# A change to a kernel

A Trainium2 kernel in raw Bass. Each change is traced through the code before it is run; then its result is given, and at the end why.

## The inputs

From the reference program:

~~~python
kernel_name = 'mk_adaln_d1_jaxref_r4_50fd78'
~~~

The reference program's inputs, by name, type and shape:

~~~text
L0_attn_x: float32 [8, 1024, 256]
L0_attn_W_q: float32 [256, 256]
L0_attn_W_k: float32 [256, 256]
L0_attn_W_v: float32 [256, 256]
L0_attn_W_o: float32 [256, 256]
L0_attn_W_down_kv: float32 [256, 64]
L0_attn_W_up_k: float32 [64, 256]
L0_attn_W_up_v: float32 [64, 256]
L0_ffn_w_gate: float32 [704, 256]
L0_ffn_w_up: float32 [704, 256]
L0_ffn_w_down: float32 [256, 704]
L0_c: float32 [8, 256]
L0_wmod: float32 [256, 1536]
~~~

## The kernel

This version passes the check below. Parts that the changes do not touch are left out, as marked.

~~~python
from contextlib import ExitStack
import concourse.bass as bass
from concourse import mybir
F32 = mybir.dt.float32
BF16 = mybir.dt.bfloat16
U32 = mybir.dt.uint32
ALU = mybir.AluOpType
ACT = mybir.ActivationFunctionType
AX = mybir.AxisListType
P = 128
B, S, D = 8, 1024, 256
H, HD, DL = 16, 16, 64
FF = 704
FP4_BLOCK = 16
EPS = 1e-5
DC = D // P
TILES = S // P
HALF = 512
UH = 4
UNITS = H // UH
TERMS = 6
KROWS = TERMS * HD
Q_TERMS = (0, 0, 1, 1, 0, 2)
K_TERMS = (0, 1, 0, 1, 2, 0)
Q_LOW, Q_UP, K_LOW, K_UP = range(4)
VW = 32
ROWS = KROWS + 3
TOEPLITZ = 2 * S - P
QUANT_STEPS = 10
MAGIC_ROOT = (2.0 ** 22 / 6.0) ** 0.5
MAGIC_BASE = 2.0 ** 24 / 3.0
IC = -(-FF // P)
# ... lines 33 to 38 stand in the diff
    st = ctx.enter_context(ExitStack())
    def sb(name, shape, dt):
        return st.enter_context(nc.sbuf_tensor(name, shape, dt))
    def sem(name):
        return st.enter_context(nc.semaphore(name))
    c_cols = sb("c_cols", [P, DC, B], F32)
    wmod_lo = sb("wmod_lo", [P, DC, 2 * D], F32)
    wk = sb("wk", [P, DC, D], F32)
    wv = sb("wv", [P, DC, D], F32)
    wkv = sb("wkv", [P, DC, D], F32)
    wkv_t = sb("wkv_t", [P, DC, D], F32)
    wd = sb("wd", [P, DC, DL], F32)
    mod_ps = st.enter_context(nc.psum_tensor("mod_ps", [P, HALF], F32))
    turn_ps = st.enter_context(nc.psum_tensor("turn_ps", [P, HALF], F32))
    down_ps = st.enter_context(nc.psum_tensor("down_ps", [P, HALF], F32))
# ... lines 54 to 76 left out
    def _(pe):
# ... lines 78 to 91 left out
        for r in range(DC):
            for k in range(DC):
                mm = pe.matmul(down_ps[:, r * DL:(r + 1) * DL], wkv_t[:, k, r * P:(r + 1) * P], wd[:, k, :],
# ... lines 95 to 97 left out
    def _(dve):
        dve.wait_ge(weights_in, 16 * 8)
        nc.vector.tensor_tensor(wkv[:], wk[:], wv[:], ALU.add).then_inc(wkv_sum, 1)
# ... lines 101 to 103 left out
        nc.vector.tensor_scalar(keep["mod_cols"][:, n:2 * n], mod_ps[:, n:2 * n], 1.0, None,
                                ALU.add).then_inc(setup_done, 1)
# ... lines 106 to 108 left out
        nc.vector.tensor_copy(keep["wkvd"][:].rearrange("p k n -> p (k n)"),
                              down_ps[:, 0:DC * DL]).then_inc(setup_done, 1)
        nc.vector.tensor_scalar(keep["wq_s"][:], keep["wq"][:], float(D) ** -0.5, None, ALU.mult).then_inc(setup_done, 1)
        dve.wait_ge(setup_done, 4)
    st.close()
def project_stage(nc, ctx, t, keep):
    st = ctx.enter_context(ExitStack())
    TH = HALF // P
    BLOCKS = 8
    RING = 8
    def sb(name, shape, dt):
        return st.enter_context(nc.sbuf_tensor(name, shape, dt))
    def sem(name):
        return st.enter_context(nc.semaphore(name))
# ... lines 123 to 131 left out
    rows = sb("rows", [P, 2, S], F32)
    full = sb("full", [P, RING, HALF], F32)
    rest = sb("rest", [P, RING, HALF], F32)
    parts = sb("parts", [P, RING, 3, HALF], BF16)
    v_out = [sb(f"v_out{i}", [P, TH, H, VW], F32) for i in range(2)]
    xt_ps = st.enter_context(nc.psum_tensor("xt_ps", [P, DC, HALF], F32))
    q_ps = st.enter_context(nc.psum_tensor("q_ps", [P, DC, HALF], F32))
    lat_ps = st.enter_context(nc.psum_tensor("lat_ps", [P, HALF], F32))
    v_ps = st.enter_context(nc.psum_tensor("v_ps", [P, HALF], F32))
    k_ps = st.enter_context(nc.psum_tensor("k_ps", [P, DC, HALF], F32))
    rows_loaded, v_preset, toeplitz_loaded = sem("rows_loaded"), sem("v_preset"), sem("toeplitz_loaded")
    x_loaded = [sem(f"x_loaded{i}") for i in range(2)]
    stats_done, aggr_done, var_ready, rstd_ready, xhat_ready = (
        sem("stats_done"), sem("aggr_done"), sem("var_ready"), sem("rstd_ready"), sem("xhat_ready"))
# ... lines 146 to 158 left out
    def _(sp):
        sp.dma_start(rows[:], t["decay_rows"]).then_inc(rows_loaded, 16)
# ... lines 161 to 199 left out
    def _(dve):
# ... lines 201 to 203 left out
        dve.wait_ge(rows_loaded, 16)
        def statistics(b, hf):
# ... lines 206 to 210 left out
            dve.wait_ge(rows_loaded, 16)
# ... lines 212 to 215 left out
            nc.vector.tensor_scalar(var_eps[:], mean_var[:, :, 1], EPS, None, ALU.add).then_inc(var_ready, 1)
        def normalise(b, hf):
            h = 2 * b + hf
            dve.wait_ge(rstd_ready, h + 1)
            for i in range(TH):
                op = nc.vector.tensor_scalar(xhat[hf][:, i, :], x_in[hf][:, i, :], mean_var[:, i, 0:1],
                                             rstd[:, i:i + 1], ALU.subtract, ALU.mult)
# ... lines 223 to 225 left out
        def splits(b, hf):
            h = 2 * b + hf
            def scaled(n):
# ... lines 229 to 231 left out
                op = nc.vector.tensor_tensor(full[:, n % RING, :], source[:, chunk, :],
                                             rows[:, version ^ tensor, hf * HALF:(hf + 1) * HALF], ALU.mult)
# ... lines 234 to 237 left out
            def without_high(n):
                dve.wait_ge(high_ready, BLOCKS * h + n + 1)
                nc.vector.tensor_tensor(rest[:, n % RING, :], full[:, n % RING, :], parts[:, n % RING, 0, :],
                                        ALU.subtract).then_inc(rest_ready, 1)
            for n in range(BLOCKS + 1):
                if n < BLOCKS:
                    scaled(n)
# ... lines 245 to 260 left out
    def _(pool):
# ... lines 262 to 265 left out
        for i in range(2):
            nc.gpsimd.memset(v_out[i][:, :, :, HD:HD + 1], 1.0).then_inc(v_preset, 1)
        pool.wait_ge(v_preset, 5)
        def inverse_std(h):
            pool.wait_ge(var_ready, h + 1)
            nc.gpsimd.tensor_tensor(rstd[:], var_eps[:], minus_half[:], ALU.pow).then_inc(rstd_ready, 1)
# ... lines 272 to 336 left out
    def _(act):
# ... lines 338 to 355 left out
        def copy_latent(b, hf):
            h = 2 * b + hf
            act.wait_ge(lat_ready, h + 1)
            nc.scalar.activation(lat_t[hf][:], lat_ps[0:DL, :], ACT.Copy).then_inc(lat_copied, 1)
        def copy_v(b, hf):
            h = 2 * b + hf
            act.wait_ge(v_free[hf], 16 * UNITS * (b + 1))
            for i, bank in enumerate((v_ps, lat_ps)):
                act.wait_ge(v_ready, 2 * h + i + 1)
                nc.scalar.activation(
                    v_out[hf][:, 2 * i:2 * i + 2, :, 0:HD],
                    bank[:].rearrange("p (t h c) -> p t h c", t=2, h=H), ACT.Copy).then_inc(v_copied, 1)
            act.wait_ge(v_copied, 2 * (h + 1))
            act.sem_inc(lat_free, 1)
        def high(b, hf, n):
# ... lines 371 to 373 left out
            nc.scalar.activation(parts[:, n % RING, 0, :], full[:, n % RING, :], ACT.Copy).then_inc(high_ready, 1)
        def middle(b, hf, n):
            act.wait_ge(rest_ready, BLOCKS * (2 * b + hf) + n + 1)
            nc.scalar.activation(parts[:, n % RING, 1, :], rest[:, n % RING, :], ACT.Copy).then_inc(middle_ready, 1)
# ... lines 378 to 395 left out
def load_stack(sp, t, dst, terms, b, u, version, loaded):
    for n, part in enumerate(terms):
        sp.dma_start(dst[n * HD:(n + 1) * HD],
                     t["splits"][b, version, part, u * UH * HD:(u + 1) * UH * HD, :].rearrange(
                         "(h d) s -> d h s", d=HD)).then_inc(loaded, 16)
def attend_stage(nc, ctx, t, w):
    st = ctx.enter_context(ExitStack())
# ... lines 403 to 411 left out
    RING = 3
# ... lines 413 to 415 left out
    def sb(name, shape, dt):
        return st.enter_context(nc.sbuf_tensor(name, shape, dt))
    def sem(name):
        return st.enter_context(nc.semaphore(name))
# ... lines 420 to 438 left out
    max_ps = st.enter_context(nc.psum_tensor("max_ps", [P, 2, S], F32))
    score_ps = st.enter_context(nc.psum_tensor("score_ps", [P, RING, HALF], F32))
    pv_ps = st.enter_context(nc.psum_tensor("pv_ps", [P, HALF], F32))
# ... lines 442 to 493 left out
    def _(sp):
# ... lines 495 to 513 left out
        def load_shift(unit, hf):
# ... lines 515 to 517 left out
            sp.dma_start(shift[:, hf], t["max_whole"].rearrange("(h c) q -> h (c q)", c=TILES)[
                :, hf * HALF:(hf + 1) * HALF].unsqueeze(0).broadcast_to([P, UH, HALF])).then_inc(shift_loaded[hf], 16)
        def store_out(unit, hf):
            b, u, n = unit // UNITS, unit % UNITS, 2 * unit + hf
            queries = slice(hf * HALF, (hf + 1) * HALF)
            sp.wait_ge(out_copied, n + 1)
            for h in range(UH):
                sp.dma_start(t["attn_t"][b, u * UH + h, :, queries],
                             out_t[h * VW:h * VW + HD, n % OUTS, :]).then_inc(out_stored[n % OUTS], 16)
            sp.dma_start(t["sums"][b, u * UH:(u + 1) * UH, queries],
                         out_t[HD:P:VW, n % OUTS, :]).then_inc(out_stored[n % OUTS], 16)
# ... lines 529 to 556 left out
        full = FF // P
        for dst, src in ((w["wdn"][:], t["w_down"].rearrange("(k p) n -> p k n", p=P)),
                         (w["wgu"][:, 0:full, :], t["w_gate"][0:full * P, :].rearrange("(k p) n -> p k n", p=P)),
                         (w["wgu"][0:LAST_I, full, :], t["w_gate"][full * P:FF, :]),
                         (w["wgu"][LAST_I:P, full, :], t["w_up"][0:P - LAST_I, :]),
                         (w["wgu"][:, full + 1:GC, :], t["w_up"][P - LAST_I:FF, :].rearrange("(k p) n -> p k n", p=P))):
# ... lines 563 to 569 left out
    def _(pool):
# ... lines 571 to 576 left out
        def decay_diagonal(unit, g):
# ... lines 578 to 581 left out
            nc.gpsimd.tensor_tensor(diag[:, g % 2], diag[:, g % 2], diag_decay[:].unsqueeze(1).broadcast_to([P, UH, P]),
                                    ALU.mult).then_inc(diag_decayed, 1)
# ... lines 584 to 606 left out
    def _(pe):
# ... lines 608 to 630 left out
        def scores(b, u, g, h):
# ... lines 632 to 638 left out
            ks = slice(kb * P, (kb + 1) * P)
# ... lines 640 to 649 left out
        def diagonals(b, u, g):
            unit, kb = UNITS * b + u, g % TILES
            ks = slice(kb * P, (kb + 1) * P)
# ... lines 653 to 705 left out
    def _(act):
        def copy_out(unit, hf):
# ... lines 708 to 711 left out
            nc.scalar.activation(out_t[:, n % OUTS, :], pv_ps[:], ACT.Copy).then_inc(out_copied, 1)
# ... lines 713 to 722 left out
        def copy_diagonal(b, u, g):
# ... lines 724 to 727 left out
            nc.scalar.activation(diag[:, g % 2].rearrange("p h n -> p (h n)"), score_ps[:, at % RING, :],
                                 ACT.Copy).then_inc(ring_drained, 1)
        def copy_turned(unit):
# ... lines 731 to 736 left out
            nc.scalar.activation(max_turned[:], bank[0:3 * UH * TILES, 0:P // 2].bitcast(BF16),
                                 ACT.Copy).then_inc(max_turn_copied, 1)
            nc.scalar.activation(max_whole[:], bank[0:UH * TILES, P:2 * P], ACT.Copy).then_inc(max_turn_copied, 1)
# ... lines 740 to 774 left out
    def _(dve):
        nc.vector.tensor_copy(ident_bf[:], w["ident"][:]).then_inc(ident_ready, 1)
        dve.wait_ge(const_loaded, 16)
        def maxima(b, u, i):
# ... lines 779 to 782 left out
            nc.vector.tensor_tensor_reduce(unread[:, i % 2, :], max_ps[:, i % 2, :], toeplitz[:, at:at + S],
                                           1.0, -3.0e38, ALU.mult, ALU.max,
                                           row_max[:, u % 2, i:i + 1]).then_inc(maxima_done, 1)
        def split_maxima(b, u, part):
            unit, whole = UNITS * b + u, row_max[:, u % 2]
            if part == 0:
                dve.wait_ge(maxima_done, MAX_TILES * (unit + 1))
                nc.vector.tensor_copy(max_parts[:, 0, :], whole).then_inc(max_parts_ready, 1)
            elif part == 1:
# ... lines 792 to 801 left out
        def decay_diagonal(b, u, g):
            dve.wait_ge(ring_drained, ring_at["diagonal", UNITS * b + u, g] + 1)
            nc.vector.tensor_tensor(diag[:, g % 2], diag[:, g % 2], diag_decay[:].unsqueeze(1).broadcast_to([P, UH, P]),
                                    ALU.mult).then_inc(late_decayed, 1)
# ... lines 806 to 851 left out
def by_block(v):
    return v.unsqueeze(2).broadcast_to([P, v.shape[-1], FP4_BLOCK])
def quantise_step(nc, step, x, buf, scale_part):
    width = x.shape[-1]
    n = width // FP4_BLOCK
    amax, scale, inverse, lowered = (scale_part[:, i, 0:n] for i in range(4))
# ... lines 858 to 860 left out
    if step == 1:
        return nc.vector.tensor_scalar(scale, amax, 1.0 / 6.0, 1e-12, ALU.mult, ALU.max)
    if step == 2:
        return nc.vector.reciprocal(inverse, scale)
    if step == 3:
        return nc.vector.tensor_scalar(lowered, inverse, 1.0 - 2.0 ** -24, None, ALU.mult)
    if step == 4:
        return nc.vector.tensor_tensor(in_blocks(unit_x), in_blocks(x), by_block(lowered), ALU.mult)
    if step == 5:
        return nc.vector.tensor_scalar(magic.bitcast(U32), unit_x.bitcast(U32), 0x7F800000, None, ALU.bitwise_and)
    if step == 6:
        return nc.vector.tensor_scalar(magic, magic, 1.0, 1.5 * 2.0 ** 22, ALU.max, ALU.mult)
    if step == 7:
        return nc.vector.tensor_tensor(unit_x, unit_x, magic, ALU.add)
    if step == 8:
        return nc.vector.tensor_tensor(unit_x, unit_x, magic, ALU.subtract)
    return nc.vector.tensor_tensor(in_blocks(x), in_blocks(unit_x), by_block(scale), ALU.mult)
def scale_step(nc, step, x, unit_x, scale_part, floor):
    n = x.shape[-1] // FP4_BLOCK
    amax, scale, inverse = (scale_part[:, i, 0:n] for i in range(3))
    if step == 0:
        return nc.vector.tensor_reduce(amax, in_blocks(x), AX.X, ALU.max, apply_absolute_value=True)
    if step == 1:
        return nc.vector.scalar_tensor_tensor(scale, amax, 1.0 / 6.0, floor[:, 0:n], ALU.mult, ALU.max)
    if step == 2:
# ... lines 886 to 891 stand in the diff
        return st.enter_context(nc.sbuf_tensor(name, shape, dt))
    def sem(name):
        return st.enter_context(nc.semaphore(name))
    wmod_hi = w["wmod_hi"]
    mod = sb("mod", [B, 4, D], F32)
    sign = sb("sign", [B, 2, D], F32)
# ... lines 898 to 929 stand in the diff
            for k in range(DC):
                mm = pe.matmul(mod_ps[0:B, j, :], w["silu_c"][:, k, :],
                               wmod_hi[:, k, 2 * j:2 * j + 2, :].rearrange("p a n -> p (a n)"),
                               start=(k == 0), stop=(k == DC - 1))
        mm.then_inc(mod_ready, 1)
        n = 0
        for i in range(IC):
            r = P if i < IC - 1 else LAST_I
            if n >= 2:
                pe.wait_ge(w_copied, n - 1)
            for k in range(DC):
                mm = pe.transpose(turn_ps[0:r, n % 2, k * P:(k + 1) * P], wdn[:, k, i * P:i * P + r], w["ident"][:])
            mm.then_inc(w_turned, 1)
            n += 1
        for k, j0 in GU_GROUPS:
            pe.wait_ge(w_copied, n - 1)
            for j in range(j0, min(j0 + 4, GC)):
                mm = pe.transpose(turn_ps[:, n % 2, (j - j0) * P:(j - j0 + 1) * P], wgu[:, j, k * P:(k + 1) * P],
# ... lines 948 to 971 stand in the diff
            act.wait_ge(w_turned, n + 1)
            nc.scalar.activation(wd_t[0:r, i, :], turn_ps[0:r, n % 2, 0:D], ACT.Copy).then_inc(w_copied, 1)
            n += 1
        for k, j0 in GU_GROUPS:
            j1 = min(j0 + 4, GC)
            act.wait_ge(w_turned, n + 1)
# ... lines 978 to 987 stand in the diff
        nc.vector.tensor_copy(mod[:, 2, :], mod_ps[0:B, 1, 0:D]).then_inc(mod_step, 1)
        dve.wait_ge(mod_step, 1)
        nc.vector.tensor_scalar(sign[:], sign[:], -1.0, None, ALU.add).then_inc(mod_step, 1)
        nc.vector.tensor_scalar(mod[:, 3, :], mod_ps[0:B, 1, D:2 * D], -1.0, -1.0, ALU.mult, ALU.add).then_inc(mod_step, 1)
        dve.wait_ge(mod_step, 4)
# ... lines 993 to 1013 stand in the diff
    N = B * TILES
    NORM_ATTENTION = 0
    PROJECT = NORM = 1
    MODULATE = 2
    ROUND_INPUT = 3
    TURN_INPUT = 4
    GATE_UP = 5
    HIDDEN = 6
    TURN_HIDDEN = 7
    DOWN = STORE = 8
    assert DOWN == STORE <= TILES
    def sb(name, shape, dt):
# ... lines 1026 to 1035 stand in the diff
    mean_var = sb("mean_var2", [P, 2], F32)
    var_eps = sb("var_eps2", [P, 1], F32)
    minus_half = sb("minus_half2", [P, 1], F32)
    rstd = sb("rstd2", [P, 1], F32)
    centred = sb("centred", [P, D], F32)
    normed = sb("normed", [P, D], F32)
    floor = sb("floor", [P, FF // FP4_BLOCK], F32)
    magic_base = sb("magic_base", [P, 1], F32)
    scaled = sb("scaled", [P, D], F32)
    h2 = [sb(f"h2_{i}", [P, D], F32) for i in range(4)]
    silu = sb("silu", [P, FF], F32)
    hid = [sb(f"hid{i}", [P, FF], F32) for i in range(2)]
    hid_t = [sb(f"hid_t{i}", [P, IC, P], F32) for i in range(2)]
    hid_buf = [[sb(f"hid_buf{i}{n}", [P, FF], F32) for n in "um"] for i in range(2)]
    hid_scale = [sb(f"hid_scale{i}", [P, 3, FF // FP4_BLOCK], F32) for i in range(2)]
    h2_buf = [[sb(f"h2_buf{i}{n}", [P, D], F32) for n in "um"] for i in range(2)]
    h2_scale = [sb(f"h2_scale{i}", [P, 3, D // FP4_BLOCK], F32) for i in range(2)]
    y_out = [sb(f"y_out{i}", [P, D], F32) for i in range(2)]
    gu_ps = st.enter_context(nc.psum_tensor("gu_ps", [P, 3 * HALF], F32))
    turn_ps = st.enter_context(nc.psum_tensor("fturn_ps", [P, HALF], F32))
# ... lines 1056 to 1062 stand in the diff
    ln_step, var_ready, rstd_ready, normed_ready, scaled_ready, h2_ready = (
        sem("ln_step"), sem("var_ready2"), sem("rstd_ready2"), sem("normed_ready"), sem("scaled_ready"), sem("h2_ready"))
    h2_step, h2_done, h2_turned, gu_ready, silu_ready = (
        sem("h2_step"), sem("h2_done"), sem("h2_turned"), sem("gu_ready"), sem("silu_ready"))
    hid_ready, hid_step, hid_rounded, hid_done = sem("hid_ready"), sem("hid_step"), sem("hid_rounded"), sem("hid_done")
    centred_ready, h2_squared, h2_magic, hid_squared, hid_magic = (
# ... lines 1069 to 1074 stand in the diff
    block = st.enter_context(nc.Block())
    def tile_at(b, i, lag):
        b, i = b + (i - lag) // TILES, (i - lag) % TILES
        return None if isinstance(b, int) and not 0 <= b < B else (b, i)
    def run(iteration):
        for i in range(TILES):
            iteration(0, i)
        for b in range(1, B):
            for i in range(TILES):
                iteration(b, i)
        for i in range(max(DOWN, STORE)):
            iteration(B, i)
    @block.sync
    def _(sp):
        def load(b, i):
            n = TILES * b + i
# ... lines 1091 to 1126 stand in the diff
            pe.wait_ge(hid_done, TILES * b + i + 1)
            pe.wait_ge(hid_copied, 2 * (TILES * b + i))
            for c in range(IC):
                rows = P if c < IC - 1 else LAST_I
                mm = pe.transpose(hid_ps[0:rows, c * P:(c + 1) * P], hid[i % 2][:, c * P:c * P + rows], w["ident"][:])
            mm.then_inc(hid_turned, 1)
        def turn_input(b, i):
            n = TILES * b + i
            pe.wait_ge(h2_done, n + 1)
            pe.wait_ge(turned_copied, n)
            for k in range(DC):
                mm = pe.transpose(turn_ps[:, k * P:(k + 1) * P], h2[i % 4][:, k * P:(k + 1) * P],
                                  w["ident"][:])
# ... lines 1140 to 1149 left out
        def iteration(b, i):
            if tile_at(b, i, PROJECT):
                project(*tile_at(b, i, PROJECT))
            if tile_at(b, i, DOWN):
                down(*tile_at(b, i, DOWN))
            if tile_at(b, i, TURN_INPUT):
                turn_input(*tile_at(b, i, TURN_INPUT))
            if tile_at(b, i, TURN_HIDDEN):
                turn_hidden(*tile_at(b, i, TURN_HIDDEN))
            if tile_at(b, i, GATE_UP):
                gate_up(*tile_at(b, i, GATE_UP))
        run(iteration)
    @block.scalar
    def _(act):
        for i in range(2):
            act.sem_inc(y_free[i], 16)
        def copy_turned(b, i):
            act.wait_ge(h2_turned, TILES * b + i + 1)
            nc.scalar.activation(turned[i % 2][:].rearrange("p k n -> p (k n)"), turn_ps[:, 0:DC * P],
                                 ACT.Copy).then_inc(turned_copied, 1)
# ... lines 1170 to 1176 left out
        def normalise(b, i):
            n = TILES * b + i
            act.wait_ge(centred_ready, n + 1)
            act.wait_ge(rstd_ready, n + 1)
            if n > 0:
                act.wait_ge(scaled_ready, n)
            nc.scalar.activation(normed[:], centred[:], ACT.Copy, scale=rstd[:]).then_inc(normed_ready, 1)
        def input_magic(b, i):
            n = TILES * b + i
            unit_x, magic = h2_buf[i % 2]
            act.wait_ge(preset, 3)
# ... lines 1188 to 1203 left out
        def copy_hidden(b, i):
            n = TILES * b + i
            act.wait_ge(hid_turned, n + 1)
            full = IC - 1
            nc.scalar.activation(hid_t[i % 2][:, 0:full, :].rearrange("p c n -> p (c n)"),
                                 hid_ps[:, 0:full * P], ACT.Copy).then_inc(hid_copied, 1)
            nc.scalar.activation(hid_t[i % 2][0:LAST_I, full, :], hid_ps[0:LAST_I, full * P:(full + 1) * P],
                                 ACT.Copy).then_inc(hid_copied, 1)
# ... lines 1212 to 1214 left out
        def iteration(b, i):
            if tile_at(b, i, MODULATE):
                normalise(*tile_at(b, i, MODULATE))
            if tile_at(b, i, TURN_INPUT):
                copy_turned(*tile_at(b, i, TURN_INPUT))
            if tile_at(b, i, ROUND_INPUT):
                input_magic(*tile_at(b, i, ROUND_INPUT))
            if tile_at(b, i, HIDDEN):
                hidden_magic(*tile_at(b, i, HIDDEN))
            if tile_at(b, i, TURN_HIDDEN):
                copy_hidden(*tile_at(b, i, TURN_HIDDEN))
            if tile_at(b, i, NORM):
                centre(*tile_at(b, i, NORM))
            if tile_at(b, i, GATE_UP):
                silu_gate(*tile_at(b, i, GATE_UP))
            if tile_at(b, i, STORE):
                store(*tile_at(b, i, STORE))
        run(iteration)
        for i in range(2):
            act.wait_ge(y_free[i], 16 * (1 + N // 2))
    @block.gpsimd
    def _(pool):
        nc.gpsimd.memset(minus_half[:], -0.5).then_inc(preset, 1)
        pool.wait_ge(preset, 1)
        nc.gpsimd.memset(floor[:], 1e-12).then_inc(preset, 1)
# ... lines 1240 to 1245 stand in the diff
            if not (isinstance(b, int) and n < 2):
                pool.wait_ge(projected, n - 1)
            pool.wait_ge(tile_loaded[i % 4], count)
            nc.gpsimd.tensor_tensor(attn[i % 2][:], attn_in[i % 4][:], inverse_in[i % 4][:],
                                    ALU.mult).then_inc(attn_ready, 1)
        def inverse_std(b, i):
            pool.wait_ge(var_ready, TILES * b + i + 1)
            nc.gpsimd.tensor_tensor(rstd[:], var_eps[:], minus_half[:], ALU.pow).then_inc(rstd_ready, 1)
        def modulate(b, i):
            n = TILES * b + i
            count, turned_count = held(pool, n + 1), held(pool, n - 3)
            pool.wait_ge(preset, 1)
# ... lines 1258 to 1267 stand in the diff
            nc.gpsimd.tensor_tensor(in_blocks(h2[i % 4][:]), in_blocks(h2_buf[i % 2][0][:]),
                                    by_block(h2_scale[i % 2][:, 1, :]), ALU.mult).then_inc(h2_done, 1)
        def hidden_product(b, i):
            n = TILES * b + i
            unit_x, magic = hid_buf[i % 2]
            pool.wait_ge(hid_step, HID_STEPS * (n + 1))
            nc.gpsimd.tensor_tensor(unit_x[:], unit_x[:], magic[:], ALU.subtract).then_inc(hid_rounded, 1)
            pool.wait_ge(hid_rounded, n + 1)
# ... lines 1276 to 1287 stand in the diff
                hidden_product(*tile_at(b, i, HIDDEN))
        run(iteration)
    @block.vector
    def _(dve):
        dve.sem_inc(down_free, 1)
        def residual(b, i):
            n = TILES * b + i
            dve.wait_ge(projected, n + 1)
            nc.vector.tensor_tensor(x1[i][:], out_ps[:, 0:D], res_in[i % 4][:], ALU.add).then_inc(x1_ready, 1)
        def statistics(b, i, step):
            n = TILES * b + i
            if step == 0:
                dve.wait_ge(x1_ready, n + 1)
                nc.vector.bn_stats(stats[:], x1[i][:]).then_inc(ln_step, 1)
            elif step == 1:
                count = held(dve, 2 * n + 1)
                dve.wait_ge(preset, 3)
                if n > 0:
                    dve.wait_ge(centred_ready, n)
                dve.wait_ge(ln_step, count)
# ... lines 1308 to 1313 stand in the diff
            unit_x, magic = h2_buf[i % 2]
            if step == 0:
                dve.wait_ge(preset, 3)
                dve.wait_ge(h2_ready, n + 1)
                if n >= 2:
                    dve.wait_ge(h2_done, n - 1)
            else:
                dve.wait_ge(h2_step, H2_STEPS * n + step)
            if step < 4:
                op = scale_step(nc, step, h2[i % 4][:], unit_x[:], h2_scale[i % 2], floor)
            elif step == 4:
                dve.wait_ge(h2_magic, n + 1)
                op = nc.vector.tensor_tensor(unit_x[:], unit_x[:], magic[:], ALU.add)
# ... lines 1327 to 1329 left out
        def hidden(b, i):
# ... lines 1331 to 1334 left out
            nc.vector.tensor_tensor(hid[i % 2][:], gu_ps[:, FF:GU], silu[:], ALU.mult).then_inc(hid_ready, 1)
        def round_hidden(b, i, step):
            n = TILES * b + i
            unit_x, magic = hid_buf[i % 2]
            if step == 0:
                dve.wait_ge(hid_ready, n + 1)
            else:
                dve.wait_ge(hid_step, HID_STEPS * n + step)
            if step < 4:
                op = scale_step(nc, step, hid[i % 2][:], unit_x[:], hid_scale[i % 2], floor)
            else:
                dve.wait_ge(hid_magic, n + 1)
                op = nc.vector.tensor_tensor(unit_x[:], unit_x[:], magic[:], ALU.add)
            op.then_inc(hid_step, 1)
        def residual_out(b, i):
            n = TILES * b + i
# ... lines 1351 to 1356 stand in the diff
                hidden(*now_hidden)
            for step in range(4):
                if now_input:
                    round_input(*now_input, step)
                if now_hidden:
                    round_hidden(*now_hidden, step)
            if now_norm:
                residual(*now_norm)
                statistics(*now_norm, 0)
                statistics(*now_norm, 1)
            if now_input:
                round_input(*now_input, 4)
            if now_norm:
                statistics(*now_norm, 2)
            if now_input:
                round_input(*now_input, 5)
            if now_hidden:
# ... lines 1374 to 1379 stand in the diff
                 ident, decay_rows, toeplitz, diag_decay, out, stages="spaf"):
    t = {"x": x, "wq": wq, "wk": wk, "wv": wv, "wo": wo, "w_down_kv": w_down_kv, "w_up_k": w_up_k,
         "w_up_v": w_up_v, "w_gate": w_gate, "w_up": w_up, "w_down": w_down, "c": c, "wmod": wmod,
         "ident": ident, "decay_rows": decay_rows, "toeplitz": toeplitz,
         "diag_decay": diag_decay, "out": out}
    t["splits"] = nc.dram_tensor("splits", (B, 4, 3, D, S), BF16, kind="Internal").ap()
# ... lines 1386 to 1391 stand in the diff
        def sb(stack, name, shape, dt=F32):
            return stack.enter_context(nc.sbuf_tensor(name, shape, dt))
        w = {"ident": sb(ctx, "ident_sb", [P, P]), "silu_c": sb(ctx, "silu_c", [P, DC, B]),
             "wgu": sb(ctx, "wgu", [P, GC, D]), "wdn": sb(ctx, "wdn", [P, DC, FF]),
             "wmod_hi": sb(ctx, "wmod_hi", [P, DC, 4, D])}
        with ExitStack() as middle:
            w["first_low"] = [sb(middle, n + "_low0", [P, UH, S], BF16) for n in "qk"]
            w["first_low_loaded"] = middle.enter_context(nc.semaphore("low_loaded0"))
            w["toeplitz"] = sb(middle, "toeplitz_sb", [P, TOEPLITZ])
            with ExitStack() as front:
                keep = dict(w)
                for name, shape in {"wq": [P, DC, D], "wq_s": [P, DC, D], "wup_k": [DL, D], "wup_v": [DL, D],
                                    "wkvd": [P, DC, DL], "mod_cols": [P, 2 * DC * B]}.items():
                    keep[name] = sb(front, name + "_sb", shape)
                if "s" in stages:
                    setup_stage(nc, ctx, t, keep)
                if "p" in stages:
                    project_stage(nc, ctx, t, keep)
# ... lines 1410 to 1418 stand in the diff
_INS = ["L0_attn_x", "L0_attn_W_q", "L0_attn_W_k", "L0_attn_W_v", "L0_attn_W_o", "L0_attn_W_down_kv",
        "L0_attn_W_up_k", "L0_attn_W_up_v", "L0_ffn_w_gate", "L0_ffn_w_up", "L0_ffn_w_down", "L0_c", "L0_wmod"]
def constants():
    import numpy as np
    decay = float(np.float32(0.01))
    centred = np.arange(S) - S / 2.0
    rows = np.exp(decay * np.stack([-centred, centred]))
    ahead = np.arange(TOEPLITZ)[None, :] - (S - P) - np.arange(P)[:, None]
    behind = np.arange(P)[:, None] - np.arange(P)[None, :]
    return {
        "ident": np.eye(P, dtype=np.float32),
        "decay_rows": np.ascontiguousarray(np.broadcast_to(rows.astype(np.float32), (P, 2, S))),
# ... lines 1431 to 1433 left out
def kernel(**inputs):
# ... lines 1435 to 1441 left out
    for name, a in named.items():
        arrays[f"in_{name}"] = a
        args.append(nc.dram_tensor(f"in_{name}", a.shape, _mybir.dt.from_np(a.dtype), kind="ExternalInput").ap())
    out = nc.dram_tensor("out_0", (B, S, D), F32, kind="ExternalOutput").ap()
# ... lines 1446 to 1448 left out
~~~

## The check

Each version is built for the chip and then run in the instruction-level simulator with its race detector on. The run must end, and the outputs must be finite and agree with the reference within bounds. A version can fail by a data race, a semaphore race, a deadlock, NaN or inf, wrong values, a read of memory that it has not written, or a refusal by the build. The simulator fills memory that was never written with NaN and refuses most reads of bytes that still belong to an earlier tile. The race detector takes semaphore waits and drains, with what follows from them, as order. Queue order serves between TensorE's matmuls and transposes, except in the row-tile case below; on another engine it does not order a compute instruction's write after an earlier compute instruction's read, whatever the distance. It also counts as data races, when nothing orders them, two engines on one PSUM bank and 32-partition quadrant, reads included; two matmuls from different row tiles of one tiling mode into one bank and quadrant; and two Pool instructions in which different Q7 cores both read or both write the same 16 partitions, the cores being counted from each operand's start partition. A wait on an engine's compute instruction covers its earlier compute instructions. Most reads of SBUF or PSUM bytes last written under another tensor's name are refused, padding included.

## Change 1, to the kernel above

~~~diff
--- before.py
+++ after.py
@@ -33,6 +33,7 @@
 LAST_I = FF - (IC - 1) * P
 GU = 2 * FF
 GC = GU // P
+READY = 4
 def held(eng, value):
     return value if isinstance(value, int) else eng.compute_val(value)
 def setup_stage(nc, ctx, t, keep):
@@ -886,6 +887,17 @@
         return nc.vector.reciprocal(inverse, scale)
     return nc.vector.scalar_tensor_tensor(in_blocks(unit_x), in_blocks(x), 1.0 - 2.0 ** -24, by_block(inverse),
                                           ALU.mult, ALU.mult)
+def load_attention(sp, t, w, b, i):
+    sp.dma_start(w["attn_in"][i % 4][:], t["attn_t"][b, :, :, i * P:(i + 1) * P].rearrange(
+        "(k h) d s -> (h d) k s", k=DC)).then_inc(w["tile_loaded"][i % 4], 16)
+def load_inverse(sp, t, w, b, i):
+    heads = H // DC
+    for k in range(DC):
+        sp.dma_start(w["inverse_in"][i % 4][:, k, :], t["inverse"][
+            b, k * heads:(k + 1) * heads, i * P:(i + 1) * P].unsqueeze(1).broadcast_to([heads, HD, P])
+                     ).then_inc(w["tile_loaded"][i % 4], 16)
+def load_residual(sp, t, w, b, i):
+    sp.dma_start(w["res_in"][i % 4][:], t["x"][b, i * P:(i + 1) * P, :]).then_inc(w["tile_loaded"][i % 4], 16)
 def feed_setup_stage(nc, ctx, t, w):
     st = ctx.enter_context(ExitStack())
     def sb(name, shape, dt):
@@ -898,32 +910,41 @@
     size = sb("size", [B, 2, D], F32)
     select = sb("select", [B, B, P], F32)
     wgu, wdn = w["wgu"], w["wdn"]
-    wd_t = sb("wd_t", [P, IC, D], F32)
-    wo = sb("wo", [P, DC, D], F32)
+    wd_t, wo = w["wd_t"], w["wo"]
     sums = sb("sums", [P, S], F32)
     inverse = sb("inverse", [P, S], F32)
-    row_ps = st.enter_context(nc.psum_tensor("row_ps", [P, 2, 2, HALF], F32))
+    row_ps = st.enter_context(nc.psum_tensor("row_ps", [P, 2, HALF], F32))
     mod_ps = st.enter_context(nc.psum_tensor("wmod_ps", [P, 2, HALF], F32))
     turn_ps = st.enter_context(nc.psum_tensor("wturn_ps", [P, 2, HALF], F32))
     wo_loaded = sem("wo_loaded")
     select_ready, mod_ready, mod_step, rows_ready, rows_copied = (
         sem("select_ready"), sem("mod_ready"), sem("mod_step"), sem("rows_ready"), sem("rows_copied"))
-    w_turned, w_copied, gated = sem("w_turned"), sem("w_copied"), sem("gated")
+    w_turned, w_copied, gated, padded = sem("w_turned"), sem("w_copied"), sem("gated"), sem("padded")
+    mod_stored = sem("mod_stored")
     sums_loaded, sums_inverted, inverse_stored = sem("sums_loaded"), sem("sums_inverted"), sem("inverse_stored")
     block = st.enter_context(nc.Block())
-    MOD_STEPS, SCALINGS = 6, 3
+    MOD_STEPS = 6
     GU_GROUPS = [(k, j) for k in range(DC) for j in range(0, GC, 4)]
     @block.sync
     def _(sp):
         sp.dma_start(sums[:], t["sums"].rearrange("b h s -> (b h) s")).then_inc(sums_loaded, 16)
         sp.dma_start(wo[:], t["wo"].rearrange("(k p) n -> p k n", p=P)).then_inc(wo_loaded, 16)
+        for i in range(READY):
+            load_attention(sp, t, w, 0, i)
+            load_residual(sp, t, w, 0, i)
         sp.wait_ge(sums_inverted, 1)
         sp.dma_start(t["inverse"].rearrange("b h s -> (b h) s"), inverse[:]).then_inc(inverse_stored, 16)
+        sp.wait_ge(mod_step, MOD_STEPS)
+        sp.dma_start(t["mod"], mod[:]).then_inc(mod_stored, 16)
         sp.wait_ge(inverse_stored, 16)
+        for i in range(READY):
+            load_inverse(sp, t, w, 0, i)
+        sp.wait_ge(mod_stored, 16)
     @block.gpsimd
     def _(pool):
         nc.gpsimd.tensor_copy(select[:], w["ident"][0:B, 0:B].unsqueeze(2).broadcast_to([B, B, P])
                               ).then_inc(select_ready, 1)
+        nc.gpsimd.memset(wd_t[LAST_I:P, IC - 1, :], 0.0).then_inc(padded, 1)
     @block.tensor
     def _(pe):
         for j in range(2):
@@ -948,24 +969,14 @@
                                   w["ident"][:])
             mm.then_inc(w_turned, 1)
             n += 1
-        def rows(b):
-            if b >= 2:
-                pe.wait_ge(gated, SCALINGS * (b - 1))
-                pe.wait_ge(rows_copied, b - 1)
-            for j in range(2):
-                mm = pe.matmul(row_ps[:, b % 2, j, :], select[:, b, :],
-                               mod[:, 2 * j:2 * j + 2, :].rearrange("p a n -> p (a n)"), start=True, stop=True)
-            mm.then_inc(rows_ready, 1)
         pe.wait_ge(mod_step, MOD_STEPS)
         pe.wait_ge(select_ready, 1)
-        for b in range(B):
-            rows(b)
+        for j in range(2):
+            mm = pe.matmul(row_ps[:, j, :], select[:, 0, :],
+                           mod[:, 2 * j:2 * j + 2, :].rearrange("p a n -> p (a n)"), start=True, stop=True)
+        mm.then_inc(rows_ready, 1)
     @block.scalar
     def _(act):
-        def copy_rows(b):
-            act.wait_ge(rows_ready, b + 1)
-            nc.scalar.activation(w["rows"][:, b].rearrange("p a n -> p (a n)"), row_ps[:, b % 2, 1, :],
-                                 ACT.Copy).then_inc(rows_copied, 1)
         n = 0
         for i in range(IC):
             r = P if i < IC - 1 else LAST_I
@@ -978,10 +989,14 @@
             nc.scalar.activation(w["wgu_t"][:, k, j0 * P:j1 * P], turn_ps[:, n % 2, 0:(j1 - j0) * P],
                                  ACT.Copy).then_inc(w_copied, 1)
             n += 1
-        for b in range(B):
-            copy_rows(b)
+        act.wait_ge(rows_ready, 1)
+        nc.scalar.activation(w["rows"][:, 0, 2:4].rearrange("p a n -> p (a n)"), row_ps[:, 1, :],
+                             ACT.Copy).then_inc(rows_copied, 1)
+        act.wait_ge(rows_copied, 1)
     @block.vector
     def _(dve):
+        dve.wait_ge(sums_loaded, 16)
+        nc.vector.reciprocal(inverse[:], sums[:]).then_inc(sums_inverted, 1)
         dve.wait_ge(mod_ready, 1)
         gates = mod_ps[0:B, 0, :].rearrange("p (a n) -> p a n", a=2)
         nc.vector.tensor_scalar(sign[:], gates, 0.0, 2.0, ALU.is_ge, ALU.mult).then_inc(mod_step, 1)
@@ -993,21 +1008,15 @@
         nc.vector.tensor_tensor(size[:], gates, sign[:], ALU.mult).then_inc(mod_step, 1)
         dve.wait_ge(mod_step, 5)
         nc.vector.scalar_tensor_tensor(mod[:, 0:2, :], size[:], 0.25, sign[:], ALU.max, ALU.mult).then_inc(mod_step, 1)
-        dve.wait_ge(sums_loaded, 16)
-        nc.vector.reciprocal(inverse[:], sums[:]).then_inc(sums_inverted, 1)
         dve.wait_ge(wo_loaded, 16)
         dve.wait_ge(w_copied, IC)
-        full = IC - 1
-        for b in range(B):
-            dve.wait_ge(rows_ready, b + 1)
-            ga, gb = row_ps[:, b % 2, 0, 0:D], row_ps[:, b % 2, 0, D:2 * D]
-            nc.vector.tensor_tensor(w["wo_g"][:, b], wo[:], ga.unsqueeze(1).broadcast_to([P, DC, D]),
-                                    ALU.mult).then_inc(gated, 1)
-            nc.vector.tensor_tensor(w["wd_g"][:, b, 0:full], wd_t[:, 0:full, :],
-                                    gb.unsqueeze(1).broadcast_to([P, full, D]), ALU.mult).then_inc(gated, 1)
-            nc.vector.tensor_tensor(w["wd_g"][0:LAST_I, b, full], wd_t[0:LAST_I, full, :], gb[0:LAST_I],
-                                    ALU.mult).then_inc(gated, 1)
-        dve.wait_ge(gated, SCALINGS * B)
+        dve.wait_ge(padded, 1)
+        dve.wait_ge(rows_ready, 1)
+        nc.vector.tensor_tensor(w["wo_g"][:, 0], wo[:], row_ps[:, 0, 0:D].unsqueeze(1).broadcast_to([P, DC, D]),
+                                ALU.mult).then_inc(gated, 1)
+        nc.vector.tensor_tensor(w["wd_g"][:, 0], wd_t[:], row_ps[:, 0, D:2 * D].unsqueeze(1).broadcast_to([P, IC, D]),
+                                ALU.mult).then_inc(gated, 1)
+        dve.wait_ge(gated, 2)
     st.close()
 def feed_stage(nc, ctx, t, w):
     st = ctx.enter_context(ExitStack())
@@ -1026,10 +1035,8 @@
         return st.enter_context(nc.sbuf_tensor(name, shape, dt))
     def sem(name):
         return st.enter_context(nc.semaphore(name))
-    attn_in = [sb(f"attn_in{i}", [P, DC, P], F32) for i in range(4)]
-    inverse_in = [sb(f"inverse_in{i}", [P, DC, P], F32) for i in range(4)]
+    attn_in, inverse_in, res_in, tile_loaded = (w[n] for n in ("attn_in", "inverse_in", "res_in", "tile_loaded"))
     attn = [sb(f"attn{i}", [P, DC, P], F32) for i in range(2)]
-    res_in = [sb(f"res_in{i}", [P, D], F32) for i in range(4)]
     turned = [sb(f"turned{i}", [P, DC, P], F32) for i in range(2)]
     x1 = [sb(f"x1_{i}", [P, D], F32) for i in range(TILES)]
     stats = sb("stats2", [P, 6], F32)
@@ -1056,7 +1063,6 @@
     out_ps = st.enter_context(nc.psum_tensor("fout_ps", [P, HALF], F32))
     down_ps = st.enter_context(nc.psum_tensor("fdown_ps", [P, HALF], F32))
     hid_ps = st.enter_context(nc.psum_tensor("hid_ps", [P, 2 * HALF], F32))
-    tile_loaded = [sem(f"tile_loaded{i}") for i in range(4)]
     y_free = [sem(f"y_free{i}") for i in range(2)]
     preset, attn_ready, turned_copied, projected, x1_ready = (
         sem("preset"), sem("attn_ready"), sem("turned_copied"), sem("projected"), sem("x1_ready"))
@@ -1069,6 +1075,8 @@
         sem("centred_ready"), sem("h2_squared"), sem("h2_magic"), sem("hid_squared"), sem("hid_magic"))
     hid_turned, hid_copied, down_ready = sem("hid_turned"), sem("hid_copied"), sem("down_ready")
     down_free = sem("down_free")
+    rows_loaded, gated = sem("mod_rows_loaded"), sem("feed_gated")
+    GATINGS = 3
     LOADS = 4
     H2_STEPS = 6
     HID_STEPS = 5
@@ -1091,36 +1099,42 @@
             if not (isinstance(b, int) and n < 4):
                 sp.wait_ge(x1_ready, n - 3)
                 sp.wait_ge(attn_ready, n - 3)
-            tokens = slice(i * P, (i + 1) * P)
-            sp.dma_start(attn_in[i % 4][:], t["attn_t"][b, :, :, tokens].rearrange(
-                "(k h) d s -> (h d) k s", k=DC)).then_inc(tile_loaded[i % 4], 16)
-            heads = H // DC
-            for k in range(DC):
-                sp.dma_start(inverse_in[i % 4][:, k, :], t["inverse"][b, k * heads:(k + 1) * heads, tokens].unsqueeze(
-                    1).broadcast_to([heads, HD, P])).then_inc(tile_loaded[i % 4], 16)
-            sp.dma_start(res_in[i % 4][:], t["x"][b, i * P:(i + 1) * P, :]).then_inc(tile_loaded[i % 4], 16)
-        for i in range(TILES):
-            load(0, i)
-        for b in range(1, B):
+            load_attention(sp, t, w, b, i)
+            load_inverse(sp, t, w, b, i)
+            load_residual(sp, t, w, b, i)
+        def load_rows(b):
+            if b >= 2:
+                sp.wait_ge(h2_ready, TILES * (b - 1))
+                sp.wait_ge(gated, GATINGS * (b - 2))
+            sp.dma_start(w["rows"][:, b % 2], t["mod"][b].unsqueeze(0).broadcast_to([P, 4, D])).then_inc(rows_loaded, 16)
+        for b in range(B):
             for i in range(TILES):
-                load(b, i)
+                if b > 0 or i >= READY:
+                    load(b, i)
+                if i == 5 and b < B - 1:
+                    load_rows(b + 1)
     @block.tensor
     def _(pe):
         def project(b, i):
             n = TILES * b + i
             pe.wait_ge(attn_ready, n + 1)
             pe.wait_ge(x1_ready, n)
+            if b > 0 and i == 0:
+                pe.wait_ge(gated, GATINGS * (b - 1) + 1)
             for k in range(DC):
-                mm = pe.matmul(out_ps[:, 0:D], attn[i % 2][:, k, :], w["wo_g"][:, b, k, :],
+                mm = pe.matmul(out_ps[:, 0:D], attn[i % 2][:, k, :], w["wo_g"][:, b % 2, k, :],
                                start=(k == 0), stop=(k == DC - 1))
             mm.then_inc(projected, 1)
         def down(b, i):
             n = TILES * b + i
             pe.wait_ge(hid_copied, 2 * n + 2)
             pe.wait_ge(down_free, n + 1)
+            if n == 0:
+                pe.wait_ge(preset, 5)
+            if b > 0 and i == 0:
+                pe.wait_ge(gated, GATINGS * b)
             for c in range(IC):
-                rows = P if c < IC - 1 else LAST_I
-                mm = pe.matmul(down_ps[:, 0:D], hid_t[i % 2][0:rows, c, :], w["wd_g"][0:rows, b, c, :],
+                mm = pe.matmul(down_ps[:, 0:D], hid_t[i % 2][:, c, :], w["wd_g"][:, b % 2, c, :],
                                start=(c == 0), stop=(c == IC - 1))
             mm.then_inc(down_ready, 1)
         def turn_hidden(b, i):
@@ -1240,6 +1254,9 @@
         pool.wait_ge(preset, 2)
         nc.gpsimd.memset(magic_base[:], MAGIC_BASE).then_inc(preset, 1)
         pool.wait_ge(preset, 3)
+        for i in range(2):
+            nc.gpsimd.memset(hid_t[i][LAST_I:P, IC - 1, :], 0.0).then_inc(preset, 1)
+        pool.wait_ge(preset, 5)
         def normalise_attention(b, i):
             n = TILES * b + i
             count = held(pool, 16 * LOADS * ((TILES // 4) * b + i // 4 + 1))
@@ -1258,10 +1275,12 @@
             if not (isinstance(b, int) and n < 4):
                 pool.wait_ge(h2_turned, turned_count)
             pool.wait_ge(normed_ready, count)
-            nc.gpsimd.tensor_tensor(scaled[:], normed[:], w["rows"][:, b, 1, :], ALU.mult).then_inc(scaled_ready, 1)
+            if b > 0 and i == 0:
+                pool.wait_ge(rows_loaded, 16 * b)
+            nc.gpsimd.tensor_tensor(scaled[:], normed[:], w["rows"][:, b % 2, 3, :], ALU.mult).then_inc(scaled_ready, 1)
             pool.wait_ge(preset, 1)
             pool.wait_ge(scaled_ready, count)
-            nc.gpsimd.tensor_tensor(h2[i % 4][:], scaled[:], w["rows"][:, b, 0, :], ALU.add).then_inc(h2_ready, 1)
+            nc.gpsimd.tensor_tensor(h2[i % 4][:], scaled[:], w["rows"][:, b % 2, 2, :], ALU.add).then_inc(h2_ready, 1)
         def input_product(b, i):
             n = TILES * b + i
             pool.wait_ge(h2_step, H2_STEPS * (n + 1))
@@ -1276,12 +1295,12 @@
             nc.gpsimd.tensor_tensor(in_blocks(hid[i % 2][:]), in_blocks(unit_x[:]),
                                     by_block(hid_scale[i % 2][:, 1, :]), ALU.mult).then_inc(hid_done, 1)
         def iteration(b, i):
+            if tile_at(b, i, NORM_ATTENTION):
+                normalise_attention(*tile_at(b, i, NORM_ATTENTION))
             if tile_at(b, i, MODULATE):
                 modulate(*tile_at(b, i, MODULATE))
             if tile_at(b, i, NORM):
                 inverse_std(*tile_at(b, i, NORM))
-            if tile_at(b, i, NORM_ATTENTION):
-                normalise_attention(*tile_at(b, i, NORM_ATTENTION))
             if tile_at(b, i, ROUND_INPUT):
                 input_product(*tile_at(b, i, ROUND_INPUT))
             if tile_at(b, i, HIDDEN):
@@ -1308,6 +1327,8 @@
                 nc.vector.bn_aggr(mean_var[:], stats[:]).then_inc(ln_step, 1)
             else:
                 dve.wait_ge(ln_step, 2 * n + 2)
+                if n > 0:
+                    dve.wait_ge(rstd_ready, n)
                 nc.vector.tensor_scalar(var_eps[:], mean_var[:, 1:2], EPS, None, ALU.add).then_inc(var_ready, 1)
         def round_input(b, i, step):
             n = TILES * b + i
@@ -1351,6 +1372,22 @@
             dve.wait_ge(down_ready, n + 1)
             dve.wait_ge(y_free[i % 2], 16 * ((TILES // 2) * b + i // 2 + 1))
             nc.vector.tensor_tensor(y_out[i % 2][:], down_ps[:, 0:D], x1[i][:], ALU.add).then_inc(down_free, 1)
+        def gate_output(b):
+            dve.wait_ge(rows_loaded, 16 * b)
+            if b > 1:
+                dve.wait_ge(projected, TILES * (b - 1))
+            nc.vector.tensor_tensor(w["wo_g"][:, b % 2], w["wo"][:],
+                                    w["rows"][:, b % 2, 0, :].unsqueeze(1).broadcast_to([P, DC, D]),
+                                    ALU.mult).then_inc(gated, 1)
+        def gate_down(b, part):
+            n = IC // 2
+            chunks = slice(part * n, (part + 1) * n)
+            dve.wait_ge(rows_loaded, 16 * b)
+            if b > 1:
+                dve.wait_ge(down_ready, TILES * (b - 1))
+            nc.vector.tensor_tensor(w["wd_g"][:, b % 2, chunks], w["wd_t"][:, chunks],
+                                    w["rows"][:, b % 2, 1, :].unsqueeze(1).broadcast_to([P, n, D]),
+                                    ALU.mult).then_inc(gated, 1)
         def iteration(b, i):
             now_hidden, now_input, now_norm = (tile_at(b, i, lag) for lag in (HIDDEN, ROUND_INPUT, NORM))
             if now_hidden:
@@ -1374,6 +1411,10 @@
                 round_hidden(*now_hidden, 4)
             if tile_at(b, i, DOWN):
                 residual_out(*tile_at(b, i, DOWN))
+            if i == 7 and b < B - 1:
+                gate_output(b + 1)
+            if i in (3, 4) and 0 < b < B:
+                gate_down(b, i - 3)
         run(iteration)
     st.close()
 def block_kernel(nc, x, wq, wk, wv, wo, w_down_kv, w_up_k, w_up_v, w_gate, w_up, w_down, c, wmod,
@@ -1386,6 +1427,7 @@
     t["v"] = nc.dram_tensor("v_padded", (B, UNITS, P, TILES, UH * VW), F32, kind="Internal").ap()
     t["attn_t"] = nc.dram_tensor("attn_t", (B, H, HD, S), F32, kind="Internal").ap()
     t["sums"] = nc.dram_tensor("sums_dram", (B, H, S), F32, kind="Internal").ap()
+    t["mod"] = nc.dram_tensor("mod_rows", (B, 4, D), F32, kind="Internal").ap()
     t["inverse"] = nc.dram_tensor("inverse_dram", (B, H, S), F32, kind="Internal").ap()
     t["max_whole"] = nc.dram_tensor("max_whole_dram", (UH * TILES, P), F32, kind="Internal").ap()
     with ExitStack() as ctx:
@@ -1410,9 +1452,14 @@
             if "a" in stages:
                 attend_stage(nc, ctx, t, w)
         if "f" in stages:
-            w["rows"] = sb(ctx, "rows_sb", [P, B, 2, D])
-            w["wo_g"] = sb(ctx, "wo_g", [P, B, DC, D])
-            w["wd_g"] = sb(ctx, "wd_g", [P, B, IC, D])
+            w["rows"] = sb(ctx, "rows_sb", [P, 2, 4, D])
+            w["wo"], w["wd_t"] = sb(ctx, "wo", [P, DC, D]), sb(ctx, "wd_t", [P, IC, D])
+            w["wo_g"] = sb(ctx, "wo_g", [P, 2, DC, D])
+            w["wd_g"] = sb(ctx, "wd_g", [P, 2, IC, D])
+            w["attn_in"] = [sb(ctx, f"attn_in{i}", [P, DC, P]) for i in range(4)]
+            w["inverse_in"] = [sb(ctx, f"inverse_in{i}", [P, DC, P]) for i in range(4)]
+            w["res_in"] = [sb(ctx, f"res_in{i}", [P, D]) for i in range(4)]
+            w["tile_loaded"] = [ctx.enter_context(nc.semaphore(f"tile_loaded{i}")) for i in range(4)]
             w["wgu_t"] = sb(ctx, "wgu_t", [P, DC, GU])
             feed_setup_stage(nc, ctx, t, w)
             feed_stage(nc, ctx, t, w)
~~~

### Trace

1. Hunks in order:
   - READY = 4.
   - Three load helpers on `attn_in`, `inverse_in`, `res_in` and `tile_loaded[i % 4]`.
   - `feed_setup_stage`: `wd_t`/`wo` now come from `w`; `row_ps` is [P,2,HALF], two banks. SP preloads tiles 0..3 and stores `t["mod"]`. Pool zeroes `wd_t[64:128,5]`. Only batch 0 is gated, and the reciprocal moves first.
   - `feed_stage`: `rows`, `wo_g`, `wd_g` have two batch slots. `load_rows`, `gate_output`, `gate_down`, `rows_loaded` and `gated` are new. `down` contracts 128 rows of every chunk, and `hid_t` pads are zeroed. Pool's `normalise_attention` moves first, and a `rstd_ready` wait is added.
   - `block_kernel`: allocations, and DRAM `mod_rows`.

2. Space. `rows` 16→8 KiB, `wo_g` 16→4, `wd_g` 48→12; the buffers moved to `ctx` existed in one stage or the other. Usage shrinks. Setup PSUM is 2+2+2 banks.

3. Does `tile_loaded` count right for tiles 0..3? Setup issues attention (16), residual (16) and two inverse DMAs (32): 64 = 16*LOADS. Pool waits `16 * LOADS * (0 + 0 + 1)` = 64, the full sum, so no partial mix can meet it. The feed loop skips `b == 0, i < 4`. Tile 4 waits `x1_ready` ≥ 1 and `attn_ready` ≥ 1; the latter follows the 64-wait, so rounds do not mix. `inverse` is read only after `inverse_stored` 16.

4. Is `attn_t` complete at setup's start? Its stores share `out_stored` with the `sums` stores, and setup already read `sums` there. The attend tail is left out, but the two kinds of store are counted together in the printed lines.

5. `mod`: `mod_step` gets six increments on DVE, so waiting for 6 sees all four planes. The store is waited at `mod_stored` 16, so feed reads of `t["mod"][b]` come later.

6. Setup's batch 0. The `row_ps[:, 0]` bank is read by DVE and `row_ps[:, 1]` by ACT, both after `rows_ready`: separate banks, and PE writes no more there. `w["rows"][:, 0, 2:4]` gets mod 2 and 3; `modulate` multiplies by plane 3 and adds plane 2, matching the old 1 and 0. Planes 0:2 of slot 0 stay unwritten; is anything reading them for b = 0? `gate_output` runs for 1..7 and `gate_down` for `0 < b`, so no read comes before `load_rows(2)` fills all four.

7. Padding. LAST_I = 704 − 640 = 64. `wd_t[64:128, 5]` is zeroed and DVE waits `padded`; `wd_t[0:64, 5]` comes from ACT, covered by `w_copied` ≥ IC. `hid_t[i][64:128, 5]` gets `preset` 4 and 5, and `down` waits 5 at n = 0. ACT writes only partitions 0:64 there. 0 × 0 adds nothing, so no NaN enters.

8. Do the memsets at partition 64 collide between Q7 cores? Counted from the start partition, core 0 takes 64..79, where a full-width operation uses core 4. In feed, `pool.wait_ge(preset, 3)` stands before and `wait_ge(preset, 5)` after. In setup, `select` writes partitions 0..7 only, and DVE waits `padded` before the block ends. No overlap is left unordered.

9. `gated` counts. gate_output(1) at iteration (0,7) gives 1; gate_down(1,·) at (1,3),(1,4) gives 2, 3; gate_output(2) at (1,7) gives 4. project(1,0) needs 1, project(2,0) needs 4, down(1,0) needs 3, down(7,0) needs 21: all match. IC // 2 = 3, so two parts cover six chunks.

10. Slot reuse. gate_output(2) overwrites `wo_g` slot 0 after `projected` ≥ 8; gate_down(2) overwrites `wd_g` slot 0 after `down_ready` ≥ 8. At iteration (2,3) PE has already reached down(1,·), so the wait is satisfiable. load_rows(2) waits `h2_ready` ≥ 8, Pool's last slot-0 read; load_rows(3) adds `gated` ≥ 3, DVE's slot-1 reads.

11. Can two `load_rows` DMAs be in flight on the one `rows_loaded`, so that 16·b is met by a mix? The Trainium skill's DMA page warns of exactly that. load_rows(2) follows load(1,5), n = 13, which waits `x1_ready` ≥ 10. x1 of tile 8 needs project(1,0), which needs `gated` ≥ 1, whose instruction followed `dve.wait_ge(rows_loaded, 16)`. So DMA 1 had fully landed. At b = 6, load_rows(7) follows `x1_ready` ≥ 50, hence gate_output(6) and 96. The mix is excluded.

12. Deadlock through SP: load_rows(b+1) needs `h2_ready` ≥ 8b, produced at Pool iteration (b,1), and `gated` ≥ 3(b−1), from DVE (b−1,4). Neither needs load(b,6). DVE at (b,7) then waits the DMA, and project(b+1,0) follows in the next iteration. No cycle.

13. The Pool reorder. Formerly `attn_ready` of tile n covered inverse_std(n−1) and modulate(n−2); now it does not. Which orders leaned on that? DVE's write of `var_eps` for tile n after Pool's read for n−1: the new `dve.wait_ge(rstd_ready, n)` covers it. `rstd` overwritten while ACT reads: modulate(n−1), waiting `normed_ready` n, still precedes inverse_std(n). `scaled` rewritten after the h2 add: `normed_ready` of tile n rests on `rstd_ready` n+1, whose instruction follows modulate(n−1) on Pool. `attn` reuse keeps `projected` ≥ n−1.

14. Can the moved head block? normalise_attention(n) waits project(n−2), at PE iteration n−1, and the load of n, needing x1 of tile n−4. These need Pool work only from iteration n−1 or earlier. The `rstd_ready` ≥ n wait needs inverse_std(n−1) in Pool iteration n, while DVE stands in n+1. Tail iterations return None and skip.

15. DVE operands: the gate multiplies take two SBUF inputs starting at partition 0, broadcast over chunks; setup takes one PSUM input each. Legal. `wait_ge(gated, 0)` resembles `wait_ge(x1_ready, n)` at n = 0, a wait met at once.

16. Weighing: no fault follows from the printed lines. The riskiest new access is `load_rows` on a double-buffered slot with a shared semaphore, closed by `sp.wait_ge(x1_ready, n - 3)` before it together with its `h2_ready` and `gated` waits. The left-out ACT lines hold residual risk, chiefly for an order that leaned on the old Pool sequence. The forecast is a pass.

Verdict before the run: it passes the check (chance of passing: 83 in 100).

### Result

The version passed the check. It also gave the right result on a Trainium2 chip.

## Why change 1 passed

A near version failed with a data race:

~~~text
RaceCondition: Single-core race (core 0)
WRITE(var_eps2) without proper synchronization with prior op READ(var_eps2) which is Pool instruction #666, but this WRITE is only synchronized with Pool instructions through #665.
Prior Instruction I-33504 :  PL TensorTensor wait:S[var_ready2]>=1 out=[dt.float32@rstd2_set:[[1, 128], [1, 1]]] in=[dt.float32@var_eps2_set:[[1, 128], [1, 1]], dt.float32@minus_half2_set:[[1, 128], [1, 1]]] op=AluOpType.pow  update:S[rstd_ready2]++1
[cut]
~~~

From that version to this one:

~~~diff
--- before.py
+++ after.py
@@ -1328,4 +1328,6 @@
             else:
                 dve.wait_ge(ln_step, 2 * n + 2)
+                if n > 0:
+                    dve.wait_ge(rstd_ready, n)
                 nc.vector.tensor_scalar(var_eps[:], mean_var[:, 1:2], EPS, None, ALU.add).then_inc(var_ready, 1)
         def round_input(b, i, step):
~~~

The easiest place to break was `var_eps`, a single [P, 1] buffer that DVE rewrites for each tile while Pool's `inverse_std` reads it. In the kernel before the change Pool issued `inverse_std` of tile n−1 before `normalise_attention` of tile n. DVE's chain `projected` → `residual` → `bn_stats` → `bn_aggr` for tile n starts from that `attn_ready`, so it covered the earlier read.

Moving `normalise_attention` to the head of Pool's iteration ends that cover: `attn_ready` of tile n now comes before `inverse_std(n-1)`. The added `dve.wait_ge(rstd_ready, n)` restores the order directly.

The near version lacks only those two lines. In its message, Pool #666 waits `var_ready2`>=1, so it is `inverse_std` of tile 0. The write is therefore likely tile 1's `tensor_scalar` into `var_eps`. It is synchronised through #665, likely the `attn` product of tile 1, which now stands just before.

The deciding rule is the check's: between two engines, here Vector and Pool, only semaphore waits and drains, with what follows from them, count as order, and a wait on an engine's compute instruction covers its earlier compute instructions, not its later ones. The message applies it.

The trace in hindsight. The forecast was right. Step 13 decided it: it names what the old Pool order covered, `inverse_std(n−1)` and `modulate(n−2)`, and closes `var_eps` with `rstd_ready` ≥ n. The near version's message confirms exactly that hazard.

One detail of step 12 is false: with `PROJECT` = 1, project(b+1,0) runs at iteration (b+1,1), two after DVE's (b,7), not in the next; its finding of no cycle stands. Recounted: `gated` 1, 3, 4 and 21; load(1,5) is n = 13 and waits 10; load(6,5) is n = 53 and waits 50, hence 96.

Step 4 rested on the left-out attend tail, and step 16 left the ACT lines open; the pass settles both for the checker. Step 16 ranked the `rows_loaded` mix as riskiest, although the near version failed at `var_eps`. The `rows_loaded` hazard without its preceding waits was not run.

To carry over. When a producer's compute instruction is moved earlier on its queue, list the compute instructions it used to follow: any consumer waiting on its semaphore was also covered for their reads. Each single-buffered operand among them that is rewritten later then needs another wait that covers it: step 13 found one already there for `scaled`, and `var_eps` got a new one with `rstd_ready`.
